# A change to a kernel

A Trainium2 kernel in raw Bass. Each change is traced through the code before it is run; then its result is given, and at the end why.

## The inputs

From the reference program:

~~~python
kernel_name = 'mk_seq_postln_d1_jaxref_r8_4fed11'
~~~

The reference program's inputs, by name, type and shape:

~~~text
L0_attn_x: float32 [4, 512, 256]
L0_attn_W_in: float32 [256, 512]
L0_attn_conv_w: float32 [256, 256, 4]
L0_attn_conv_b: float32 [256]
L0_attn_W_x: float32 [256, 160]
L0_attn_W_dt: float32 [128, 256]
L0_attn_b_dt: float32 [256]
L0_attn_A_log: float32 [256, 16]
L0_attn_D: float32 [256]
L0_attn_W_out: float32 [256, 256]
L0_ffn_w_router: float32 [256]
L0_ffn_wq: float32 [256, 2048]
L0_ffn_bq: float32 [2048]
L0_ffn_wk: float32 [256, 1024]
L0_ffn_bk: float32 [1024]
L0_ffn_wv: float32 [256, 1024]
L0_ffn_bv: float32 [1024]
L0_ffn_wo: float32 [2048, 256]
L0_ffn_w_gate: float32 [256, 1024]
L0_ffn_w_up: float32 [256, 1024]
L0_ffn_w_down: float32 [1024, 256]
L0_ffn_ln1_w: float32 [256]
L0_ffn_ln2_w: float32 [256]
~~~

## The kernel

This version passes the check below. Parts that the changes do not touch are left out, as marked.

~~~python
from contextlib import ExitStack
import numpy as np
import concourse.bass as bass
from concourse import mybir
F32 = mybir.dt.float32
BF16 = mybir.dt.bfloat16
ALU = mybir.AluOpType
ACT = mybir.ActivationFunctionType
AX = mybir.AxisListType
P = 128
HEAD_DIM = 128
N_HEADS = 16
N_KV = 8
CAPACITY = 0.125
ROPE_THETA = 10000.0
LN_EPS = 1e-5
RMS_EPS = 1e-6
# ... lines 18 to 24 stand in the diff
    -24: ("xT0", "xT1"), -23: ("cv0a",), -22: ("cv0b",), -21: ("cv0c",), -20: ("cv0d",), -19: ("cv1a",),
    -18: ("cv1b",), -17: ("cv1c",), -16: ("cv1d",), -13: ("su", "r0", "r1"), -12: ("dt",), -11: ("bc",),
    -10: ("rs", "cr", "dl0", "dl1"), -9: ("s1",), -8: ("s2",), -7: ("s3",), -6: ("s4",), -5: ("s5", "s6"),
    -3: ("du0", "du1"),
}
FIRST_FRONT = ("xT0", "xT1", "cv0a", "cv0b", "cv0c", "cv0d", "cv1a", "cv1b", "cv1c", "cv1d", "su", "dt", "bc",
               "cr", "dl0", "dl1", "rs", "s1", "r0", "r1", "s3")
EARLY = ("xT0", "xT1", "cv0a", "cv0b", "cv0c", "cv0d", "cv1a")
FIRST_BU = ("cv0c", "cv0d")
TAIL_AT = {
    2: ("y0", "y1", "g0", "g1"), 4: ("o0",), 5: ("o1",), 6: ("ls0", "ls1"), 7: ("lp0", "lp1"),
    8: ("la0", "la1"), 9: ("lx0", "lx1", "ld0", "ld1"), 10: ("sb",), 11: ("k0",), 12: ("k1",), 13: ("k2", "k3"),
# ... lines 37 to 59 left out
def block_kernel(nc, x, W_in, conv_w, conv_b, W_x, W_dt, b_dt, A_log, D, W_out, w_router, wq, bq, wk, bk, wv, bv,
                 wo, w_gate, w_up, w_down, ln1_w, ln2_w, inv_freq, out):
    B, L, DM = x.shape
    DIN, NST = A_log.shape
# ... lines 64 to 66 left out
    C = L // P
    KD = DM // P
    K = max(1, int(L * CAPACITY))
    S = B * K
    ST = S // P
    PAD = TAPS - 1
    NCOL = DM + 1
    HQK = N_HEADS + N_KV
# ... lines 75 to 98 left out
        add_rest(("cw", i))
    add_rest("wT")
# ... lines 101 to 107 stand in the diff
        b, n = t // NST, t % NST
        return [(b - 1, piece) for piece in TAIL_AT.get(n, ())] if b >= 1 else []
# ... lines 110 to 160 left out
    with ExitStack() as ctx:
        def sb(name, shape, dt=F32):
            return ctx.enter_context(nc.sbuf_tensor(name, shape, dt))
        def sem(name):
            return ctx.enter_context(nc.semaphore(name))
        bank = [ctx.enter_context(nc.psum_tensor(f"bank{i}", [P, 512], F32)) for i in range(8)]
# ... lines 167 to 176 left out
        def wait_filled(eng, name):
            i, k = fills.at[name]
            eng.wait_ge(filled[i], k + 1)
# ... lines 180 to 184 left out
        ident = sb("ident", [P, P])
        ident16 = sb("ident16", [P, P], BF16)
        ones = sb("ones", [P, P])
        before = sb("before", [P, P])
# ... lines 189 to 207 left out
        front_a, (conv_t, w_in_s, w_inT, spare) = parts("front_a", [(TAPS, KD, DIN), (KD, 2 * DIN), (KD, DM), (KD, DM)])
        conv_x = conv_raw[:].rearrange("p a b -> p (a b)").rearrange("p (t k o) -> p t k o", t=TAPS, k=KD)
        front_b, (pre, sp_e, delta, xsT) = parts("front_b", [(KD, L)] * 4)
# ... lines 211 to 213 left out
        w_out_s = sb("w_out_s", [P, KD, DM])
        NVEC = 5 * KD + N_HEADS + 2 * N_KV
        vec_rows = sb("vec_rows", [NVEC, P])
        vec = sb("vec", [P, NVEC])
# ... lines 218 to 225 stand in the diff
        sin_tab = sb("sin_tab", [P, C, HEAD_DIM])
        copies = [parts(f"copy{i}", [(KD, L)] * 3 + [(C, DM), (KD, L), (C, DM)]) for i in range(2)]
        silu_r, uT, resT, du_rows = ([copies[i][1][j] for i in range(2)] for j in range(4))
        duT, x_rows = copies[0][1][4:]
        dtT = sb("dtT", [P, L])
# ... lines 231 to 250 stand in the diff
        z = sb("z", [P, C, DM])
        compared = z[:].rearrange("p c d -> p (c d)").bitcast(BF16).rearrange("p (c j) -> p c j", c=C)
        stats = sb("stats", [P, C, 6])
# ... lines 254 to 260 stand in the diff
        ranks = sb("ranks", [P, 3, C])
# ... lines 262 to 264 left out
        onehot = sb("onehot", [P, B // 2, C, 2 * K])
# ... lines 266 to 284 left out
        NQK = 4
        qk_raw = state_buf[:, 0:2 * NQK * P].rearrange("p (a b s) -> p a b s", a=NQK, b=2)
        qk_swap = state_buf[:, 2 * NQK * P:4 * NQK * P].rearrange("p (a b s) -> p a b s", a=NQK, b=2)
        probs = y_buf[:, 0:9 * P].rearrange("p (a s) -> p a s", a=3)
        probsT = y_buf[:, 9 * P:15 * P].rearrange("p (a s) -> p a s", a=2)
        x_att = state_buf[:, 0:ST * DM].rearrange("p (t d) -> p t d", t=ST)
# ... lines 291 to 296 stand in the diff
        hT = h_buf[:, ST * DM:].rearrange("p (k s) -> p k s", k=KD)
        in_x = [sem(f"in_x{i}") for i in range(2)]
        in_w = {n: sem(f"in_{n}") for n in ("w_in", "conv0", "conv1", "vec", "w_x", "w_dt", "w_out", "a", "router", "freq",
# ... lines 300 to 302 left out
        a_ready = sem("a_ready")
# ... lines 304 to 318 left out
        delta_ready = sem("delta_ready")
        z_act = sem("z_act")
        z_dve = sem("z_dve")
        bu_filled = sem("bu_filled")
# ... lines 323 to 329 stand in the diff
        g_ready = sem("g_ready")
        var_ready = sem("var_ready")
        rstd_ready = sem("rstd_ready")
        rows_ready = sem("rows_ready")
        x1_ready = sem("x1_ready")
        diag_ready = sem("diag_ready")
        chosen_ready = sem("chosen_ready")
# ... lines 337 to 354 left out
        last_ready = sem("last_ready")
# ... lines 356 to 362 stand in the diff
            def load_x(b):
                if b >= 1:
                    wait_filled(sp, ("xT1", b - 1))
                sp.dma_start(x_rows, x[b].rearrange("(c p) d -> p c d", p=P)).then_inc(in_x[b % 2], 16)
            def load(name, dst, src):
                sp.dma_start(dst, src).then_inc(in_w[name], 16)
            for k in range(KD):
                load(f"conv{k}", conv_raw[:, k, :], conv_w[k * P:(k + 1) * P].rearrange("p i t -> p (i t)"))
            load("w_in", w_in_s, W_in.rearrange("(k p) n -> p k n", p=P))
            load_x(0)
            row = 0
            for v, n in ((conv_b, KD), (b_dt, KD), (D, KD), (ln1_w, KD), (ln2_w, KD), (bq, N_HEADS), (bk, N_KV), (bv, N_KV)):
                load("vec", vec_rows[row:row + n, :], v.rearrange("(r p) -> r p", p=P))
# ... lines 376 to 398 stand in the diff
                    sp.wait_ge(c_staged, 16 * (b + 1))
# ... lines 400 to 431 stand in the diff
            sp.wait_ge(scanned, NU)
# ... lines 433 to 438 stand in the diff
                    sp.dma_start(out[b].rearrange("(c p) d -> p c d", p=P), out_rows[:, b]).then_inc(stored, 16)
            for i in range(2):
                if i == 1:
                    sp.wait_ge(last_ready, 1)
                rows = out[B - 1, 2 * i * P:2 * (i + 1) * P].rearrange("(c p) d -> p c d", p=P)
                sp.dma_start(rows, out_rows[:, B - 1, 2 * i:2 * i + 2]).then_inc(stored, 16)
            sp.wait_ge(stored, 16 * (B + 1))
        @block.tensor
        def _(pe):
# ... lines 448 to 510 left out
            def tail(b, piece):
# ... lines 512 to 535 left out
                elif piece == "pf":
                    pe.wait_ge(chosen_ready, b + 1)
                    mm = pe.matmul(t[:, 0:C], before[:], chosen[:], start=True, stop=True)
                    for w in range(1, C):
                        mm = pe.matmul(t[:, w:C], ones[:], chosen[:, 0:C - w], start=False, stop=True,
                                       skip_group_check=True)
                elif piece == "ga":
# ... lines 543 to 549 stand in the diff
                    for i, tab in enumerate((cos_tab, sin_tab)):
                        for c in range(C):
                            mm = pe.matmul(t[:, i * P:(i + 1) * P], tab[:, c, :], onehot[:, b // 2, c, :],
# ... lines 553 to 578 stand in the diff
                wait_free(pe, name)
# ... lines 580 to 583 left out
            def make_qk(p, j):
                name = ("qk", p, j)
                wait_free(pe, name)
                if j == 0:
                    pe.wait_ge(scanned, NU)
                    pe.wait_ge(in_w["w_qk"], 32)
# ... lines 590 to 596 left out
            def make_v(v):
                p, half = v // 2, v % 2
# ... lines 599 to 606 left out
            for v in range(4):
                o, k0 = v // 2, 2 * (v % 2)
# ... lines 609 to 638 left out
            for piece in EARLY:
                front(1, piece)
                if piece == "cv0b":
                    front(0, "du0")
                    front(0, "du1")
                elif piece in FIRST_BU:
                    turn_bu(FIRST_BU.index(piece))
# ... lines 646 to 653 stand in the diff
                    turn_bu(2 * t + 3)
                for b, piece in fronts(t):
# ... lines 656 to 663 stand in the diff
                elif piece[0] == "v":
# ... lines 665 to 768 left out
        def _(act):
            seq = [0]
            def link(ins):
                seq[0] += 1
                ins.then_inc(act_seq, 1)
                act.wait_ge(act_seq, seq[0])
# ... lines 775 to 779 left out
            def front(b, piece):
# ... lines 781 to 817 left out
                elif piece == "bc":
                    if b >= 1:
                        wait_filled(act, ("cr", b - 1))
# ... lines 821 to 830 left out
                elif piece == "s1":
                    wait_drained(act, ("dl0", b))
                    if b == 0:
                        for h in range(KD):
                            wait_drained(act, (f"dl{h}", 0))
                            link(act.activation(delta[:, h, :], pre[:, h, :], ACT.Abs))
                            act.activation(sp_e[:, h, :], delta[:, h, :], ACT.Exp, scale=-1.0).then_inc(sp_exp, 1)
# ... lines 838 to 844 stand in the diff
                    if b == 0:
                        for h in range(KD):
                            act.wait_ge(sp_one, h + 1)
                            act.activation(delta[:, h, :], sp_w[:, h, :], ACT.Ln).then_inc(sp_log, 1)
# ... lines 849 to 851 left out
                    act.activation(delta, sp_w, ACT.Ln).then_inc(sp_log, KD)
            def rope_tables():
                half = HEAD_DIM // 2
                act.wait_ge(angles, 1)
                ang = z[:, 0:2, :].rearrange("p a b -> p (a b)").rearrange("p (c f) -> p c f", c=C)
                for tab, f0, sign in ((cos_tab, 0, 1.0), (sin_tab, half, -1.0)):
                    act.activation(tab[:, :, 0:half], ang[:, :, f0:f0 + half], ACT.Sin, scale=sign).then_inc(tables, 1)
                    act.activation(tab[:, :, half:], ang[:, :, f0:f0 + half], ACT.Sin).then_inc(tables, 1)
            def tail(b, piece):
                name = (piece, b)
                if piece in ("o0", "o1"):
                    o = int(piece[-1])
                    if b >= 1:
                        act.wait_ge(x1_ready, 2 * b)
                        act.wait_ge(chosen_ready, b)
                    copy_out(name, flat(z[:, 2 * o:2 * o + 2, :]))
# ... lines 868 to 876 stand in the diff
                    r = K * (b % 2)
                    wait_filled(act, name)
                    drain_done(name, act.activation(sel[r:r + K, b // 2, :], at(name)[r:r + K, 0:NCOL], ACT.Copy))
                elif piece == "cs" and b % 2 == 1:
                    wait_filled(act, name)
# ... lines 882 to 905 stand in the diff
                wait_filled(act, name)
                for k in range(KD):
                    last = act.activation(hT[:, k, p * P:(p + 1) * P], at(name)[:, k * P:(k + 1) * P], ACT.Copy,
                                          scale=vec[:, w + k:w + k + 1])
                drain_done(name, last)
            def exchange(p, j):
                name = ("qk", p, j)
# ... lines 913 to 919 stand in the diff
                for i in range(2):
                    w = BQ + 2 * j + i
                    src = at(name)[:, i * P:(i + 1) * P]
                    act.activation(qk_swap[0:mid, i0 % NQK, i, :], src[mid:, :], ACT.Identity, bias=vec[mid:, w:w + 1])
# ... lines 924 to 926 left out
            def copy_v(v):
                if v == 0:
                    wait_filled(act, ("du1", B - 1))
                copy_out(("v", v), v_rows[:, v // 2, (v % 2) * 512:(v % 2 + 1) * 512])
            for v in range(4):
                o, k = v // 2, 2 * (v % 2)
                for t in range(2):
                    name = ("cw", v)
                    wait_filled(act, name)
                    ins = act.activation(conv_t[:, k + t, :, o * P:(o + 1) * P],
                                         at(name)[:, t * KD * P:(t + 1) * KD * P].rearrange("p (i o) -> p i o", i=KD), ACT.Copy)
# ... lines 938 to 948 stand in the diff
                copy_out(("vc", v), conv_x[:, k:k + 2, j, :], at(("vc", v))[:].rearrange("p (t o) -> p t o", t=2))
            for piece in FIRST_FRONT:
                if piece == "s3":
# ... lines 952 to 954 left out
            front(0, "du0")
# ... lines 956 to 973 stand in the diff
                    front(b, piece)
# ... lines 975 to 990 left out
            scale = float(HEAD_DIM) ** -0.5
            for i in range(N_HEADS + LAG_MIX):
                if i < N_HEADS:
# ... lines 994 to 998 left out
                    act.activation(probs[:, h % 3, 0:P], at(("sc", h))[:, 0:P], ACT.Exp, bias=bias[:, h, 0:1],
                                   scale=scale, accum_out=sums[:, h, 0:1])
# ... lines 1001 to 1017 left out
            for b in range(B):
                act.wait_ge(shift_ready, b + 1)
                act.wait_ge(out_rstd, b + 1)
                for c in range(C if b < B - 1 else 2):
                    ins = act.activation(out_rows[:, b, c, :], total[:, b, c, :], ACT.Identity,
                                         scale=rstd[:, b, c:c + 1], bias=shift[:, b, c:c + 1])
                ins.then_inc(out_ready, 1)
        @block.vector
        def _(dve):
            seq = [0]
            def link(ins):
                seq[0] += 1
                ins.then_inc(dve_seq, 1)
                dve.wait_ge(dve_seq, seq[0])
            def scan(u):
                t, j = u // 2, u % 2
# ... lines 1034 to 1048 stand in the diff
                    for h in range(KD):
                        w, e, v = sp_w[:, h, :], sp_e[:, h, :], pre[:, h, :]
# ... lines 1051 to 1055 left out
                    for h in range(KD):
                        dve.wait_ge(sp_log, h + 1)
                        dve.tensor_tensor(delta[:, h, :], delta[:, h, :], sp_e[:, h, :], ALU.add).then_inc(delta_ready, 1)
                        dve.wait_ge(delta_ready, h + 1)
                        dve.sem_inc(sp_max, 1)
                        dve.wait_ge(u_ready, 1)
                        dve.tensor_tensor(duT[:, h, :], delta[:, h, :], uT[0][:, h, :], ALU.mult).then_inc(du_ready, 1)
# ... lines 1063 to 1066 left out
                elif piece == "s5" and b == 1:
                    dve.wait_ge(sp_max, KD * (b + 1))
                    dve.wait_ge(sp_rest, b)
                    dve.tensor_tensor(delta, delta, sp_e, ALU.add).then_inc(delta_ready, KD)
                elif piece == "s6" and b == 1:
                    dve.wait_ge(delta_ready, KD * (b + 1))
                    dve.wait_ge(u_ready, b + 1)
                    wait_filled(dve, ("du1", b - 1))
                    dve.tensor_tensor(duT, delta, uT[b % 2], ALU.mult).then_inc(du_ready, KD)
            def tail(b, piece):
# ... lines 1077 to 1083 stand in the diff
                                             in1=bank[Y_BANK[o]][:], op0=ALU.mult, op1=ALU.add).then_inc(y_taken, 1)
                elif piece in ("ls0", "ls1"):
                    wait_drained(dve, (f"o{o}", b))
                    layer_norm_stats(z[:, 2 * o:2 * o + 2, :], 2 * o, var_ready)
                elif piece in ("lx0", "lx1"):
                    dve.wait_ge(rows_ready, 2 * b + o + 1)
# ... lines 1090 to 1104 stand in the diff
                                          accum_out=ranks[:, 0, c:c + 1])
                    dve.tensor_scalar(compared[:, c, a:], at(name)[:, a:], score, 0.0, ALU.is_gt, ALU.add,
                                      accum_out=ranks[:, 1, c:c + 1])
                    ins = dve.scalar_tensor_tensor(out=junk[:, 1, a:a + P], in0=at(name)[:, a:a + P], scalar=score,
# ... lines 1109 to 1112 left out
                    drain_done(name, ins)
# ... lines 1114 to 1116 left out
                    dve.tensor_scalar(chosen[:], ranks[:, 2, :], float(K), None, ALU.is_lt).then_inc(chosen_ready, 1)
                    dve.wait_ge(chosen_ready, b + 1)
# ... lines 1119 to 1128 left out
            def layer_norm_stats(rows, first, signal, slot=0):
                chunks = range(first, first + rows.shape[1])
                for c in chunks:
                    ins = dve.bn_stats(stats[:, c, :], rows[:, c - first, :])
                link(ins)
                for c in chunks:
                    ins = dve.bn_aggr(mv[:, slot, c, :], stats[:, c, :])
                ins.then_inc(signal, 1)
            def norm_sum(p):
                for b in (2 * p, 2 * p + 1):
                    wait_drained(dve, ("ga", b))
                dve.tensor_tensor_reduce(h_rows[:, p, :], sel[:, p, 0:DM], sel[:, p, 0:DM], 1.0, 0.0, ALU.mult, ALU.add,
                                         ss[:, p:p + 1]).then_inc(sel_stat, 1)
            def norm_rows(p):
                dve.wait_ge(sel_stat, p + 1)
                dve.wait_ge(sel_rstd, p + 1)
                dve.tensor_scalar(h_rows[:, p, :], sel[:, p, 0:DM], rrms[:, p:p + 1], None, ALU.mult).then_inc(h_ready, 1)
            def rotate(p, j):
                name = ("qk", p, j)
                i0 = p * HQK // 2 + j
                if j == 0:
                    wait_drained(dve, ("cs", 2 * p + 1))
# ... lines 1151 to 1157 stand in the diff
                for i in range(2):
                    w = BQ + 2 * j + i
                    ins = dve.scalar_tensor_tensor(out=qk_raw[:, i0 % NQK, i, :], in0=at(name)[:, i * P:(i + 1) * P],
                                                   scalar=vec[:, w:w + 1], in1=cosT[:, tokens], op0=ALU.add, op1=ALU.mult)
                drain_done(name, ins)
                part = qk_swap[:, i0 % NQK]
                dve.tensor_tensor(part, part, sinT[:, tokens].unsqueeze(1).to_broadcast([P, 2, P]), ALU.mult)\
                   .then_inc(rope_parts, 1)
            half = HEAD_DIM // 2
            dve.wait_ge(consts, N_CONST)
            dve.wait_ge(in_w["freq"], 16)
            ang, turns = (z[:, 2 * i:2 * i + 2, :].rearrange("p a b -> p (a b)").rearrange("p (c f) -> p c f", c=C)
                          for i in range(2))
            for c in range(C):
                for f0 in (0, half):
                    ins = dve.tensor_scalar(ang[:, c, f0:f0 + half], freq[:], token_no[:, c:c + 1], None, ALU.mult)
# ... lines 1174 to 1206 left out
            scale = float(HEAD_DIM) ** -0.5
# ... lines 1208 to 1240 left out
            for p in range(ST):
                ins = dve.tensor_tensor(x_att[:, p, :], x_att[:, p, :], sel[:, p, 0:DM], ALU.subtract)
            link(ins)
            for p in range(ST):
                ins = dve.tensor_scalar(x_att[:, p, :], x_att[:, p, :], gate[:, p, 1:2], None, ALU.mult)
# ... lines 1246 to 1255 left out
            def make_change(p):
                wait_filled(dve, ("dn", p))
                drain_done(("dn", p), dve.scalar_tensor_tensor(
                    out=change[:, p, :], in0=at(("dn", p))[:, 0:DM], scalar=gate[:, p, 1:2], in1=x_att[:, p, :],
                    op0=ALU.mult, op1=ALU.add))
                wait_drained(dve, ("dn", p))
# ... lines 1262 to 1271 stand in the diff
                wait_drained(dve, ("put", i))
                layer_norm_stats(total[:, b, c:c + 2, :], c, out_var, b)
            def make_shift(b, chunks=slice(0, C)):
                dve.scalar_tensor_tensor(out=shift[:, b, chunks], in0=mv[:, b, chunks, 0], scalar=-1.0,
                                         in1=rstd[:, b, chunks], op0=ALU.mult, op1=ALU.mult).then_inc(shift_ready, 1)
# ... lines 1277 to 1304 left out
            for c in range(2, C):
                ins = dve.tensor_scalar(out_rows[:, B - 1, c, :], total[:, B - 1, c, :], mv[:, B - 1, c, 0:1],
                                        rstd[:, B - 1, c:c + 1], ALU.subtract, ALU.mult)
            ins.then_inc(last_ready, 1)
        @block.gpsimd
        def _(pool):
            seq = [0]
            def link(ins):
                seq[0] += 1
                ins.then_inc(pool_seq, 1)
                pool.wait_ge(pool_seq, seq[0])
            def const(ins):
                ins.then_inc(consts, 1)
# ... lines 1318 to 1321 left out
            link(pool.memset(causal[:], 0.0))
            const(pool.affine_select(causal[:], causal[:], [[-1, P]], ALU.is_ge, NEG, base=0, channel_multiplier=1))
            const(pool.affine_select(earlier[:], ones[:], [[-1, P]], ALU.is_gt, 0.0, base=0, channel_multiplier=1))
            const(pool.iota(slot_no[:], [[1, K]], base=0, channel_multiplier=0, allow_small_or_imprecise_dtypes=True))
# ... lines 1326 to 1333 stand in the diff
                if piece == "rs":
# ... lines 1335 to 1341 left out
                elif piece == "s2":
                    pool.wait_ge(sp_exp, KD * (b + 1))
                    pool.tensor_scalar(sp_w, sp_e, 1.0, 1.0, ALU.add, ALU.mult).then_inc(sp_one, KD)
# ... lines 1345 to 1349 left out
                elif piece == "s5" and b > 1:
                    pool.wait_ge(sp_rest, b)
                    pool.wait_ge(sp_max, KD * (b + 1))
                    pool.tensor_tensor(delta, delta, sp_e, ALU.add).then_inc(delta_ready, KD)
                    pool.wait_ge(delta_ready, KD * (b + 1))
                elif piece == "s6" and b > 1:
                    pool.wait_ge(u_ready, b + 1)
# ... lines 1357 to 1367 stand in the diff
                return pool.tensor_tensor(dst, dst, half_pow[:, 0:dst.shape[1]], ALU.pow)
            def rms(count, halves):
                pool.wait_ge(sel_stat, count)
                inv_sqrt(rrms[:, halves], ss[:, halves], RMS_EPS, 1.0 / DM).then_inc(sel_rstd, 1)
# ... lines 1372 to 1378 left out
            def tail(b, piece):
                if piece in ("g0", "g1"):
# ... lines 1381 to 1387 left out
                    pool.tensor_tensor(gT[:, :, tokens], gT[:, :, tokens], silu_r[b % 2][:, :, tokens], ALU.mult).then_inc(g_ready, 1)
                elif piece in ("lp0", "lp1"):
# ... lines 1390 to 1392 left out
                    if b >= 1:
                        pool.wait_ge(rows_ready, 2 * b)
# ... lines 1395 to 1399 left out
                elif piece in ("ld0", "ld1"):
                    o = int(piece[-1])
                    pool.wait_ge(x1_ready, 2 * b + o + 1)
# ... lines 1403 to 1409 stand in the diff
            for t in range(B * NST):
# ... lines 1411 to 1459 left out
~~~

## The check

Each version is built for the chip and then run in the instruction-level simulator with its race detector on. The run must end, and the outputs must be finite and agree with the reference within bounds. A version can fail by a data race, a semaphore race, a deadlock, NaN or inf, wrong values, a read of memory that it has not written, or a refusal by the build. The simulator fills memory that was never written with NaN and refuses most reads of bytes that still belong to an earlier tile.

## Change 1, to the kernel above

~~~diff
--- before.py
+++ after.py
@@ -18,7 +18,6 @@
 ROUND = 1.5 * 2.0**23
 TWO_PI = 2.0 * np.pi
 LAG_TURN, LAG_MIX = 2, 3
-LAG_ADD = 3
 LAG_OUT = (4, 9)
 NEG = -1.0e38
 FRONT_AT = {
@@ -101,7 +100,8 @@
     add_rest("vec")
     for i in range(4):
         add_rest(("vc", i))
-    NPAIR = NST // 2
+    NQ = NST // 4
+    QP = P // 4
     T_LAST = B * NST - 1
     NU = 2 * B * NST
     def tails(t):
@@ -218,8 +218,8 @@
         CB, BDT, DSK, LN1, LN2 = (i * KD for i in range(5))
         BQ = 5 * KD
         BV = BQ + HQK
-        a_exp = sb("a_exp", [P, 2 * KD, NST])
-        a_neg = sb("a_neg", [P, 2 * KD, NPAIR])
+        a_exp = sb("a_exp", [P, 4 * KD, NST])
+        a_neg = sb("a_neg", [P, 4 * KD, NQ])
         router = sb("router", [P, DM])
         freq = sb("freq", [P, HEAD_DIM // 2])
         cos_tab = sb("cos_tab", [P, C, HEAD_DIM])
@@ -231,20 +231,20 @@
         bcT = sb("bcT", [2 * NST, L])
         c_stage = nc.dram_tensor("c_stage", [B, NST, L], F32, kind="Internal").ap()
         b_rows = sb("b_rows", [P, 2, C, NST])
-        fold = sb("fold", [P, P // 2])
-        NDA, NBU, NH, NZ, NCW = 4, 4, 6, 2, 4
+        fold = sb("fold", [P, QP])
+        NDA, NBU, NH, NZ, NCW = 4, 4, 4, 2, 2
+        KB, NDW = 4 * KD, 12
         BU_BANK, Y_BANK = (0, 2, 3, 1), (4, 5)
-        loop_buf = sb("loop_buf", [P, NZ * 2 * C * DM + 2 * 2 * KD * L])
-        zed = loop_buf[:, 0:NZ * 2 * C * DM].rearrange("p (s c k n d) -> p s c k n d", s=NZ, c=C, k=2 * KD, n=2)
-        delta_wide = loop_buf[:, NZ * 2 * C * DM:].rearrange("p (s i l) -> p s i l", s=2, i=2 * KD)
+        Z_ALL = NZ * 4 * C * DM
+        loop_buf = sb("loop_buf", [P, Z_ALL + KB * L])
+        zed = loop_buf[:, 0:Z_ALL].rearrange("p (s c k n d) -> p s c k n d", s=NZ, c=C, k=KB, n=4)
+        delta_wide = [loop_buf[:, Z_ALL + i * L:Z_ALL + (i + 1) * L] for i in range(KB)]
+        delta_wide += [copies[1][0][:, 4 * KD * L + i * L:4 * KD * L + (i + 1) * L] for i in range(NDW - KB)]
         decay = front_a[:, 0:NDA * L].rearrange("p (s l) -> p s l", s=NDA)
         assert TAPS * KD * DIN == NDA * L
-        c_own = sb("c_own", [P, 2 * L])
-        c_wide = [w_inT.rearrange("p k d -> p (k d)"), spare.rearrange("p k d -> p (k d)"), c_own[:, 0:L], c_own[:, L:]]
+        c_wide = [w_inT.rearrange("p k d -> p (k d)"), spare.rearrange("p k d -> p (k d)")]
         state_buf = sb("state", [P, 4 * KD * L])
-        in_buf = state_buf[:].rearrange("p (s j l) -> p s j l", s=4, j=2)
-        in_copy = copies[1][0][:, 4 * KD * L:].rearrange("p (s j l) -> p s j l", s=2, j=2)
-        state = [in_buf[:, i] for i in range(4)] + [in_copy[:, i] for i in range(2)]
+        state = state_buf[:].rearrange("p (s j l) -> p s j l", s=NH, j=2)
         y_buf = state_buf[:, 4 * L:]
         gT_buf = sb("gT", [P, KD * L])
         gT = gT_buf[:].rearrange("p (k l) -> p k l", k=KD)
@@ -254,7 +254,8 @@
         mv = sb("mv", [P, B, C, 2])
         rstd = sb("rstd", [P, B, C])
         shift = sb("shift", [P, B, C])
-        x1 = sb("x1", [P, B * C, NCOL])
+        x1 = sb("x1", [P, C, NCOL])
+        x1_stage = nc.dram_tensor("x1_stage", [B, P, C, DM], F32, kind="Internal").ap()
         junk = sb("junk", [P, 2, L], BF16)
         h_buf = sb("h", [P, ST * DM + KD * S])
         score_diag = sb("score_diag", [P, C, P])
@@ -291,6 +292,7 @@
         gate_s = state_buf[:, ST * DM:ST * DM + 2 * S].rearrange("p (a s) -> p a s", a=2)
         total = loop_buf[:, FC * S:FC * S + B * C * DM].rearrange("p (b c d) -> p b c d", b=B, c=C)
         out_rows = total
+        x1_all = loop_buf[:, HQK * S:HQK * S + B * C * DM].rearrange("p (b c d) -> p b c d", b=B, c=C)
         selT = gT_buf[:].rearrange("p (t l) -> p t l", t=ST)
         change = score_diag[:].rearrange("p a b -> p (a b)").rearrange("p (t d) -> p t d", t=ST)
         h_rows = h_buf[:, 0:ST * DM].rearrange("p (t d) -> p t d", t=ST)
@@ -323,7 +325,9 @@
         weighed = sem("weighed")
         summed = sem("summed")
         y_taken = sem("y_taken")
-        in_delta = [sem(f"in_delta{i}") for i in range(2)]
+        in_delta = [sem(f"in_delta{i}") for i in range(KB)]
+        x1_stored = sem("x1_stored")
+        x1_loaded = sem("x1_loaded")
         c_staged = sem("c_staged")
         in_c = [sem(f"in_c{i}") for i in range(NCW)]
         decay_made = sem("decay_made")
@@ -356,7 +360,7 @@
         stored = sem("stored")
         N_CONST = 11
         def z_count(g, c):
-            return 2 * (c + 1) if g == 0 else C + 2 * C * (g - 1) + 2 * (c + 1)
+            return 4 * (c + 1) if g == 0 else 2 * C + 4 * C * (g - 1) + 4 * (c + 1)
         block = ctx.enter_context(nc.Block())
         @block.sync
         def _(sp):
@@ -376,23 +380,27 @@
                 row += n
             load("w_x", w_x_s[:], W_x.rearrange("(k p) n -> p k n", p=P))
             load("w_dt", w_dt_s[:], W_dt)
-            for i in range(2):
-                load("a", a_exp[i * P // 2:(i + 1) * P // 2, :, :], A_log.rearrange("(k p) n -> p k n", p=P // 2))
+            for i in range(4):
+                load("a", a_exp[i * QP:(i + 1) * QP, :, :], A_log.rearrange("(k p) n -> p k n", p=QP))
             load("freq", freq[:], inv_freq.rearrange("(o n) -> o n", o=1).partition_broadcast(P))
             load("w_out", w_out_s[:], W_out.rearrange("(k p) n -> p k n", p=P))
             load("router", router[:], w_router.rearrange("(o n) -> o n", o=1).partition_broadcast(P))
             load_x(1)
-            def widen_delta(b):
-                if b >= 2:
-                    sp.wait_ge(decay_made, 2 * NST * (b - 1))
-                for h in range(KD):
-                    sp.wait_ge(delta_ready, KD * b + h + 1)
-                    for j in range(2):
-                        for i in range(2):
-                            sp.dma_start(delta_wide[i * P // 2:(i + 1) * P // 2, b % 2, 2 * h + j, :],
-                                         delta[j * P // 2:(j + 1) * P // 2, h, :]).then_inc(in_delta[b % 2], 16)
+            def widen_delta(b, h):
+                sp.wait_ge(delta_ready, KD * b + h + 1)
+                for j in range(4):
+                    slot = KB * b + 4 * h + j
+                    if slot >= NDW:
+                        b0, k0 = (slot - NDW) // KB, (slot - NDW) % KB
+                        sp.wait_ge(decay_made, 2 * NST * b0 + KB * (NQ - 1) + k0 + 1)
+                    for i in range(4):
+                        sp.dma_start(delta_wide[slot % NDW][i * QP:(i + 1) * QP, :],
+                                     delta[j * QP:(j + 1) * QP, h, :]).then_inc(in_delta[4 * h + j], 16)
+            def store_x1(b):
+                sp.wait_ge(rows_ready, 2 * (b + 1))
+                sp.dma_start(x1_stage[b], x1[:, :, 0:DM]).then_inc(x1_stored, 16)
             def widen_c(g):
-                b, m = g // NPAIR, g % NPAIR
+                b, m = g // NQ, g % NQ
                 if m == 0:
                     wait_drained(sp, ("bc", b))
                     sp.dma_start(c_stage[b], bcT[NST:, :]).then_inc(c_staged, 16)
@@ -400,32 +408,39 @@
                 if g == 0:
                     wait_filled(sp, ("vc", 3))
                 if g >= NCW:
-                    sp.wait_ge(weighed, 2 * (g - NCW + 1))
-                for i in range(2):
-                    sp.dma_start(c_wide[g % NCW][i * P // 2:(i + 1) * P // 2, :],
-                                 c_stage[b, 2 * m + i:2 * m + i + 1, :].partition_broadcast(P // 2)).then_inc(in_c[g % NCW], 16)
+                    sp.wait_ge(weighed, 4 * (g - NCW + 1))
+                for i in range(4):
+                    sp.dma_start(c_wide[g % NCW][i * QP:(i + 1) * QP, :],
+                                 c_stage[b, 4 * m + i:4 * m + i + 1, :].partition_broadcast(QP)).then_inc(in_c[g % NCW], 16)
             for g in range(NCW):
                 widen_c(g)
-            widen_delta(0)
+            widen_delta(0, 0)
+            widen_delta(0, 1)
             load_x(2)
-            for g in range(NCW, B * NPAIR - 3):
-                if g % NPAIR == 0:
-                    widen_delta(g // NPAIR)
-                if g == NPAIR:
-                    load_x(3)
+            for g in range(NCW, B * NQ - 2):
+                b, m = g // NQ, g % NQ
                 widen_c(g)
+                if m == 0:
+                    widen_delta(b, 1)
+                elif m == 2 and b >= 1:
+                    store_x1(b - 1)
+                elif m == 3:
+                    if b == 0:
+                        load_x(3)
+                    widen_delta(b + 1, 0)
+            store_x1(B - 2)
             wait_filled(sp, ("r1", B - 1))
             wait_filled(sp, ("du1", B - 1))
-            sp.wait_ge(in_delta[(B - 1) % 2], 16 * 8 * (B // 2))
+            for k in range(KB):
+                sp.wait_ge(in_delta[k], 64 * B)
             sp.wait_ge(sp_max, KD * B)
             sp.wait_ge(du_ready, KD * B)
             sp.wait_ge(res_ready, B)
             load("w_v", w_v, wv.rearrange("(k p) n -> p k n", p=P))
-            widen_c(B * NPAIR - 3)
             load("w_o", w_o, wo.rearrange("(h p) n -> p h n", p=P))
-            widen_c(B * NPAIR - 2)
+            widen_c(B * NQ - 2)
             load("w_dn", w_dn, w_down.rearrange("(f p) n -> p f n", p=P))
-            widen_c(B * NPAIR - 1)
+            widen_c(B * NQ - 1)
             wait_drained(sp, ("o1", B - 2))
             load("w_qk", w_qk[:, :, 0:N_HEADS * HEAD_DIM], wq.rearrange("(k p) n -> p k n", p=P))
             load("w_qk", w_qk[:, :, N_HEADS * HEAD_DIM:], wk.rearrange("(k p) n -> p k n", p=P))
@@ -433,6 +448,9 @@
             sp.wait_ge(weighed, B * NST)
             load("w_gu", w_gu[:, :, 0:FF], w_gate.rearrange("(k p) n -> p k n", p=P))
             load("w_gu", w_gu[:, :, FF:], w_up.rearrange("(k p) n -> p k n", p=P))
+            store_x1(B - 1)
+            sp.wait_ge(x1_stored, 16 * B)
+            sp.dma_start(x1_all, x1_stage.rearrange("b p c d -> p b c d")).then_inc(x1_loaded, 16)
             for b in range(B):
                 sp.wait_ge(out_ready, b + 1)
                 if b < B - 1:
@@ -543,7 +561,7 @@
                     pe.wait_ge(onehot_ready, C * (b + 1))
                     r = K * (b % 2)
                     for c in range(C):
-                        mm = pe.matmul(t[r:r + K, 0:NCOL], onehot[:, b // 2, c, r:r + K], x1[:, C * b + c, :],
+                        mm = pe.matmul(t[r:r + K, 0:NCOL], onehot[:, b // 2, c, r:r + K], x1[:, c, :],
                                        start=(c == 0), stop=(c == C - 1))
                 elif piece == "cs":
                     pe.wait_ge(tables, 4)
@@ -553,26 +571,27 @@
                                            start=(c == 0), stop=(c == C - 1))
                 fill_done(name, mm)
             def turn_bu(u):
-                g, k = u // 4, u % 4
+                g, k = u // KB, u % KB
                 if u >= NBU:
                     pe.wait_ge(scanned, u - NBU + 1)
                 for c in range(C):
                     if k == 0:
                         if g == 0 and c >= C // 2:
-                            pe.wait_ge(z_dve, 2 * (c - C // 2 + 1))
+                            pe.wait_ge(z_dve, 4 * (c - C // 2 + 1))
                         else:
                             pe.wait_ge(z_act, z_count(g, c))
                     mm = turn(bank[BU_BANK[u % NBU]][:, c * P:(c + 1) * P],
                               zed[:, g % NZ, c, k].rearrange("p n d -> p (n d)"))
                 mm.then_inc(bu_filled, 1)
-            def add_states(t):
-                b, m, h = t // NST, t % NST // 2, t % 2
+            def add_states(w):
+                b, m, h = 2 * w // NST, 2 * w % NST // 4, w % 2
                 if m == 0 and b >= 1:
                     pe.wait_ge(y_taken, KD * (b - 1) + h + 1)
-                pe.wait_ge(weighed, t + 1)
-                for j in range(2):
-                    mm = pe.matmul(bank[Y_BANK[h]][j * P // 2:(j + 1) * P // 2, :], fold[:], state[t % NH][:, j, :],
-                                   start=(m == 0), stop=(m == NPAIR - 1))
+                pe.wait_ge(weighed, 2 * w + 2)
+                for j in range(4):
+                    mm = pe.matmul(bank[Y_BANK[h]][j * QP:(j + 1) * QP, :], fold[:],
+                                   state[:, (2 * w + j // 2) % NH, j % 2, :], start=(m == 0), stop=(m == NQ - 1),
+                                   tile_position=(0, j * QP))
                 mm.then_inc(summed, 1)
             def rows_to_T(name, count):
                 p = name[1]
@@ -646,8 +665,8 @@
             for t in range(B * NST):
                 if 2 * t + 2 < NU:
                     turn_bu(2 * t + 2)
-                if t >= LAG_ADD:
-                    add_states(t - LAG_ADD)
+                if t % 2 and t >= 3:
+                    add_states((t - 3) // 2)
                 for b, piece in tails(t):
                     tail(b, piece)
                 if 2 * t + 3 < NU:
@@ -656,8 +675,7 @@
                     front(b, piece)
                 if norms(t) == "ht":
                     rows_to_T(("h1T", 0), 1)
-            for t in range(T_LAST - LAG_ADD + 1, T_LAST + 1):
-                add_states(t)
+            add_states(T_LAST // 2)
             for piece in LAST_TAIL:
                 if piece[0] == "q":
                     make_qk(0, int(piece[1:]))
@@ -838,7 +856,8 @@
                         return
                     wait_drained(act, ("dl1", b))
                     act.wait_ge(du_ready, KD * b)
-                    act.wait_ge(in_delta[(b - 1) % 2], 16 * 8 * ((b + 1) // 2))
+                    for k in range(KB):
+                        act.wait_ge(in_delta[k], 64 * b)
                     link(act.activation(delta, pre, ACT.Abs))
                     act.activation(sp_e, delta, ACT.Exp, scale=-1.0).then_inc(sp_exp, KD)
                 elif piece == "s3":
@@ -868,9 +887,13 @@
                 elif piece in ("la0", "la1"):
                     o = int(piece[-1])
                     act.wait_ge(rstd_ready, 2 * b + o + 1)
+                    if b >= 1:
+                        wait_filled(act, ("ga", b - 1))
+                        act.wait_ge(chosen_ready, b)
+                        act.wait_ge(x1_stored, 16 * b)
                     wait_drained(act, (f"o{o}", b))
                     for c in range(2 * o, 2 * o + 2):
-                        ins = act.activation(x1[:, C * b + c, 0:DM], z[:, c, :], ACT.Identity, scale=rstd[:, 0, c:c + 1],
+                        ins = act.activation(x1[:, c, 0:DM], z[:, c, :], ACT.Identity, scale=rstd[:, 0, c:c + 1],
                                              bias=shift[:, 0, c:c + 1])
                     ins.then_inc(rows_ready, 1)
                 elif piece == "ga":
@@ -882,24 +905,24 @@
                     act.activation(cosT[:, (b // 2) * P:(b // 2 + 1) * P], at(name)[:, 0:P], ACT.Copy)
                     drain_done(name, act.activation(sinT[:, (b // 2) * P:(b // 2 + 1) * P], at(name)[:, P:2 * P], ACT.Copy))
             def make_z(g, c):
-                b, m = g // NPAIR, g % NPAIR
+                b, m = g // NQ, g % NQ
                 if c == 0:
                     for i in range(2):
                         wait_drained(act, (f"du{i}", b))
                     wait_drained(act, ("cr", b))
                     if g >= NZ:
-                        act.wait_ge(bu_filled, 4 * (g - NZ + 1))
-                for i in range(2):
-                    n = 2 * m + i
-                    act.activation(zed[:, g % NZ, c, :, i, :], du_rows[b % 2][:, c, :].rearrange("p (k d) -> p k d", k=2 * KD), ACT.Copy,
+                        act.wait_ge(bu_filled, KB * (g - NZ + 1))
+                for i in range(4):
+                    n = 4 * m + i
+                    act.activation(zed[:, g % NZ, c, :, i, :], du_rows[b % 2][:, c, :].rearrange("p (k d) -> p k d", k=KB), ACT.Copy,
                                    scale=b_rows[:, b % 2, c, n:n + 1]).then_inc(z_act, 1)
             def make_decay(u):
-                b, m, k = u // (2 * NST), u // 4 % NPAIR, u % 4
-                if u % (2 * NST) == 0:
-                    act.wait_ge(in_delta[b % 2], 16 * 8 * (b // 2 + 1))
+                b, m, k = u // (2 * NST), u // KB % NQ, u % KB
+                if m == 0:
+                    act.wait_ge(in_delta[k], 64 * (b + 1))
                 if u >= NDA:
                     act.wait_ge(scanned, u - NDA + 1)
-                act.activation(decay[:, u % NDA, :], delta_wide[:, b % 2, k, :], ACT.Exp,
+                act.activation(decay[:, u % NDA, :], delta_wide[(KB * b + k) % NDW], ACT.Exp,
                                scale=a_neg[:, k, m:m + 1]).then_inc(decay_made, 1)
             def rows_to_T(name, w):
                 p = name[1]
@@ -913,7 +936,7 @@
                 i0 = p * HQK // 2 + j
                 wait_filled(act, name)
                 if i0 == 0:
-                    act.wait_ge(summed, B * NST)
+                    act.wait_ge(summed, B * NST // 2)
                 if i0 >= NQK:
                     act.wait_ge(roped, i0 - NQK + 1)
                 mid = HEAD_DIM // 2
@@ -938,11 +961,11 @@
                 drain_done(name, ins)
             copy_out("wT", flat(w_inT))
             copy_out("vec", vec[:], at("vec")[:, 0:NVEC])
-            act.wait_ge(in_w["a"], 32)
+            act.wait_ge(in_w["a"], 64)
             link(act.activation(a_exp[:], a_exp[:], ACT.Exp))
-            for i in range(2):
-                half = slice(i * P // 2, (i + 1) * P // 2)
-                act.activation(a_neg[half], a_exp[half].rearrange("p k (m n) -> p k m n", n=2)[:, :, :, i], ACT.Copy,
+            for i in range(4):
+                part = slice(i * QP, (i + 1) * QP)
+                act.activation(a_neg[part], a_exp[part].rearrange("p k (m n) -> p k m n", n=4)[:, :, :, i], ACT.Copy,
                                scale=-1.0).then_inc(a_ready, 1)
             for v in range(4):
                 j, k = v // 2, 2 * (v % 2)
@@ -956,18 +979,15 @@
             front(0, "du1")
             make_z(0, 0)
             make_z(0, 1)
-            act.wait_ge(a_ready, 2)
+            act.wait_ge(a_ready, 4)
             make_decay(0)
             make_decay(1)
             front(1, "cv0d")
             for t in range(B * NST):
-                if t % 2 and t < T_LAST:
-                    make_z(t // 2 + 1, C - 1)
+                if t // 4 + 1 < B * NQ:
+                    make_z(t // 4 + 1, t % 4)
                 for u in range(2 * t + 2, min(2 * t + 4, NU)):
                     make_decay(u)
-                if t % 2 == 0 and t < T_LAST - 1:
-                    for c in range(C - 1):
-                        make_z(t // 2 + 1, c)
                 for b, piece in tails(t):
                     tail(b, piece)
                 for b, piece in fronts(t):
@@ -1034,15 +1054,15 @@
                 dve.wait_ge(bu_filled, u + 1)
                 dve.wait_ge(decay_made, u + 1)
                 if t >= NH and j == 0:
-                    dve.wait_ge(summed, t - NH + 1)
-                dve.tensor_tensor_scan(state[t % NH][:, j, :], decay[:, u % NDA, :], bank[BU_BANK[u % NBU]][:], 0.0,
+                    dve.wait_ge(summed, (t - NH) // 2 + 1)
+                dve.tensor_tensor_scan(state[:, t % NH, j, :], decay[:, u % NDA, :], bank[BU_BANK[u % NBU]][:], 0.0,
                                        ALU.mult, ALU.add).then_inc(scanned, 1)
             def make_z(c):
                 for i in range(2):
                     wait_drained(dve, (f"du{i}", 0))
                 wait_drained(dve, ("cr", 0))
-                for i in range(2):
-                    dve.tensor_scalar(zed[:, 0, c, :, i, :], du_rows[0][:, c, :].rearrange("p (k d) -> p k d", k=2 * KD), b_rows[:, 0, c, i:i + 1], None,
+                for i in range(4):
+                    dve.tensor_scalar(zed[:, 0, c, :, i, :], du_rows[0][:, c, :].rearrange("p (k d) -> p k d", k=KB), b_rows[:, 0, c, i:i + 1], None,
                                       ALU.mult).then_inc(z_dve, 1)
             def front(b, piece):
                 if piece == "s3" and b == 0:
@@ -1077,7 +1097,7 @@
                 o = int(piece[-1]) if piece[-1].isdigit() else 0
                 name = (piece, b)
                 if piece in ("y0", "y1"):
-                    dve.wait_ge(summed, NST * (b + 1) - 1 + o)
+                    dve.wait_ge(summed, NST // 2 * (b + 1) - 1 + o)
                     if b >= 1:
                         wait_filled(dve, ("o1", b - 1))
                     dve.scalar_tensor_tensor(out=gT[:, o, :], in0=uT[b % 2][:, o, :], scalar=vec[:, DSK + o:DSK + o + 1],
@@ -1090,15 +1110,15 @@
                     if b == 0:
                         dve.wait_ge(in_w["router"], 16)
                     for c in range(2 * o, 2 * o + 2):
-                        ins = dve.tensor_tensor_reduce(junk[:, c % 2, (c // 2) * DM:(c // 2 + 1) * DM], x1[:, C * b + c, 0:DM],
-                                                       router[:], 1.0, 0.0, ALU.mult, ALU.add, x1[:, C * b + c, DM:DM + 1])
+                        ins = dve.tensor_tensor_reduce(junk[:, c % 2, (c // 2) * DM:(c // 2 + 1) * DM], x1[:, c, 0:DM],
+                                                       router[:], 1.0, 0.0, ALU.mult, ALU.add, x1[:, c, DM:DM + 1])
                     ins.then_inc(x1_ready, 1)
                 elif piece in ("k0", "k1", "k2", "k3"):
                     c = o
                     name = ("sb", b)
                     wait_filled(dve, name)
                     dve.wait_ge(x1_ready, 2 * (b + 1))
-                    score = x1[:, C * b + c, DM:DM + 1]
+                    score = x1[:, c, DM:DM + 1]
                     a = c * P
                     if c:
                         dve.tensor_scalar(compared[:, c, 0:a], at(name)[:, 0:a], score, 0.0, ALU.is_ge, ALU.add,
@@ -1151,7 +1171,7 @@
                 dve.wait_ge(swapped, i0 + 1)
                 wait_filled(dve, name)
                 if i0 == 0:
-                    dve.wait_ge(summed, B * NST)
+                    dve.wait_ge(summed, B * NST // 2)
                 if i0 >= NQK:
                     dve.wait_ge(roped, i0 - NQK + 1)
                 tokens = slice(p * P, (p + 1) * P)
@@ -1262,10 +1282,12 @@
                 dve.sem_inc(change_ready, 1)
             def add_up(i):
                 b, c = i // 2, 2 * (i % 2)
+                if i == 0:
+                    dve.wait_ge(x1_loaded, 16)
                 wait_filled(dve, ("put", i))
                 src = at(("put", i))[:].rearrange("p (c d) -> p c d", c=2)
                 drain_done(("put", i), dve.scalar_tensor_tensor(
-                    out=total[:, b, c:c + 2, :], in0=x1[:, 2 * i:2 * i + 2, 0:DM], scalar=2.0, in1=src,
+                    out=total[:, b, c:c + 2, :], in0=x1_all[:, b, c:c + 2, :], scalar=2.0, in1=src,
                     op0=ALU.mult, op1=ALU.add))
             def sum_up(i):
                 b, c = i // 2, 2 * (i % 2)
@@ -1326,8 +1348,12 @@
             const(pool.iota(token_no[:], [[P, C]], base=0, channel_multiplier=1, allow_small_or_imprecise_dtypes=True))
             const(pool.memset(half_pow[:], -0.5))
             const(pool.memset(sums[:], 0.0))
-            link(pool.affine_select(fold[:], ones[:, 0:P // 2], [[-1, P // 2]], ALU.is_equal, 0.0, base=0, channel_multiplier=1))
-            const(pool.affine_select(fold[:], fold[:], [[-1, P // 2]], ALU.not_equal, 1.0, base=-P // 2, channel_multiplier=1))
+            link(pool.affine_select(fold[:], ones[:, 0:QP], [[-1, QP]], ALU.is_equal, 0.0, base=0, channel_multiplier=1))
+            for i in range(1, 4):
+                ins = pool.affine_select(fold[:], fold[:], [[-1, QP]], ALU.not_equal, 1.0, base=-i * QP, channel_multiplier=1)
+                if i < 3:
+                    link(ins)
+            const(ins)
             const(pool.memset(ranks[:, 0, 0:1], 0.0))
             pool.memset(xT[:, :, 0:PAD], 0.0).then_inc(conv_pad, 1)
             def front(b, piece):
@@ -1357,11 +1383,11 @@
                     wait_filled(pool, ("du1", b - 1))
                     pool.tensor_tensor(duT, delta, uT[b % 2], ALU.mult).then_inc(du_ready, KD)
             def weigh(t):
-                g, h = t // 2, t % 2
-                if h == 0:
-                    pool.wait_ge(in_c[g % NCW], 32 * (g // NCW + 1))
+                g = t // 4
+                if t % 4 == 0:
+                    pool.wait_ge(in_c[g % NCW], 64 * (g // NCW + 1))
                 pool.wait_ge(scanned, 2 * t + 2)
-                pool.tensor_tensor(state[t % NH], state[t % NH], c_wide[g % NCW].unsqueeze(1).to_broadcast([P, 2, L]),
+                pool.tensor_tensor(state[:, t % NH], state[:, t % NH], c_wide[g % NCW].unsqueeze(1).to_broadcast([P, 2, L]),
                                    ALU.mult).then_inc(weighed, 1)
             def inv_sqrt(dst, var, eps, scale=1.0):
                 link(pool.tensor_scalar(dst, var, scale, eps, ALU.mult, ALU.add))
@@ -1403,7 +1429,7 @@
                     if b >= 1:
                         wait_filled(pool, ("sb", b - 1))
                     for c in range(2 * o, 2 * o + 2):
-                        pool.tensor_scalar(score_diag[:, c, :], ident[:], x1[:, C * b + c, DM:DM + 1], 1.0,
+                        pool.tensor_scalar(score_diag[:, c, :], ident[:], x1[:, c, DM:DM + 1], 1.0,
                                            ALU.mult, ALU.mult).then_inc(diag_ready, 1)
             for piece in FIRST_FRONT:
                 front(0, piece)
~~~

### Trace

1. Diff in order.
- `LAG_ADD` goes; `NPAIR` becomes `NQ = NST // 4`, with `QP` = 32.
- `a_exp`, `a_neg`, `fold` change to quarter blocks.
- NH 6→4, NCW 4→2, KB = 8, NDW = 12. `loop_buf`, `zed`, `delta_wide`, `c_wide`, `state` are laid out again and `c_own` goes.
- `x1` holds one batch, staged through DRAM `x1_stage` and reloaded into `x1_all`. New semaphores are `in_delta[8]`, `x1_stored`, `x1_loaded`.
- `z_count`, which PE's `turn_bu` uses; SP: the loads of a, `widen_delta(b, h)`, `store_x1`, `widen_c`, and a new order.
- PE: `ga`, `turn_bu`, `add_states(w)`.
- ACT: waits in s1 and la, `make_z`, `make_decay`, and when `make_z` is called in the loop.
- DVE: waits on `summed`, `make_z`, x1 indices, `add_up`. Pool: `fold`, `weigh`, ld.
- `FRONT_AT` and `fronts` are not touched.

2. Sizes. With NST = 16, C = 4, L = 512, DM = 256, KD = 2, B = 4, a batch has NQ·KB = 32 units = 2·NST. `Z_ALL` = 2·4·4·256 = 8192 and the zed split gives 8192/(2·4·8·4) = 32 = d. `loop_buf` is 8192 + 4096 = 12288 words. `x1_all` spans 24·256 = 6144 to 10240, inside it. The tail of `copies[1]` is 2·KD·L = 4L words, enough for slots 8 to 11.

3. Is channel/state indexing consistent? Unit k = 4h+j holds channels 128h+32j+d, and partition i·32+d holds state 4m+i. `widen_delta` copies `delta[j*QP..., h, :]` into each quarter. `a_neg` takes n = 4m+i with A_log channel 32k+d. `zed` is (k, n, d), and `c_stage[b, 4m+i]` goes to quarter i. All agree. `fold` gets ones at p = q, q+32, q+64, q+96.

4. `add_states(w)`: w = 0 takes units 0..3 in state slots 0,0,1,1, h = 0, rows 0, 32, 64, 96 of bank 4. w = 1 takes k = 4..7, h = 1, bank 5. w = 31 gives b = 3, m = 3, h = 1. M = 32 outputs start at legal column tiles. The start flag at m = 0 clears only the written quadrant of the bank, as the Trainium skill's PSUM page states, so four quarters do not disturb one another. Calls: t = 3..63 odd give w = 0..30, then 31, so `summed` ends at 32 = `B * NST // 2`.

5. State reuse. The scan at t = 4 waits summed ≥ 1 (w = 0 covers t = 0, 1), and t = 5 also waits for 1. PE at t = 5 runs `turn_bu(12)`, needing scanned 9, hence t = 4 and summed 1, already issued at t = 3. The middle case t = 21: unit 40 belongs to t = 20, needing summed 9, w = 8, issued at t = 19. No cycle here. y0 of b waits 8(b+1)−1, which is w = 8b+6, h = 0; correct.

6. Delta slots. Batch 1 h = 0 uses slots 8..11, free. h = 1 uses 12..15 mod 12 = 0..3 after decay_made ≥ 25..28, the last reads of k 0..3 in batch 0. Batch 2 h = 0 uses slots 4..7 after 29..32. Can two batches' increments mix on `in_delta[k]`? s1 of batch b waits 64b on all eight before `delta` is rewritten, and `delta_ready` follows that. Ordered.

7. C rows. `widen_c(2)` waits weighed 4, the end of group 0. Four DMAs give 64, matching Pool's `64 * (g // NCW + 1)`. The next fill of the same semaphore comes only after weighing. The wait closes it.

8. x1. la of batch b waits filled ga(b−1), chosen_ready b and x1_stored 16b before overwriting. SP stores batches 0 and 1 at g = 6 and 10, batch 2 after the loop, batch 3 after the weighed wait. The reload follows stored 64 and weighed 64, so zed and delta reads there are over. `add_up(0)` waits x1_loaded. Other late views of `loop_buf` are in lines left out.

9. Space: loop_buf +16384, a_exp +256, fold −128, c_own −8·L = −4096, x1 −12·257·4 = −12336, so +80 bytes. The full total cannot be formed.

10. ACT's z timing: when is the first z of a new batch made, and are its du rows ready? The loop begins each t with `if t // 4 + 1 < B * NQ: make_z(t // 4 + 1, t % 4)`. At t = 0 this is make_z(1, 0), batch 0, drained earlier. At t = 4 it is make_z(2, 0), waiting bu_filled 8, which PE gives around t = 2. At t = 12 it is make_z(4, 0): b = 4 // 4 = 1, m = 0, c = 0. It runs `wait_drained(act, (f"du{i}", b))` for ("du0", 1) and ("du1", 1).

11. Who drains ("du0", 1), and when? `FRONT_AT` has `-3: ("du0", "du1")`, relative to the batch's first turn 16b, so t = 13 for b = 1. ACT's preamble calls `front(0, "du0")` and `front(0, "du1")` immediately before `make_z(0, 0)`, so ACT's `front` has work for that piece, most naturally the copy out of the bank. In the loop, `for b, piece in fronts(t)` comes after `make_z` in each trip. ACT would issue that copy at the end of t = 13, but it stands at the top of t = 12 waiting for it.

12. Does another reading of the offset save it? The old loop made z of group 8b at even t with t // 2 + 1 = 8b, t = 16b−2, one trip after the −3 slot; that fits exactly. The new loop needs it at t = 16b−4, one trip before. `fronts` itself and the body of ACT's du branch are in lines left out; escape would need the slot at 16b−5 or earlier, or a drain by another engine. PE can fill the du banks: at t = 13 its `turn_bu(28)` and `turn_bu(29)` need scanned 25 and 26, and ACT has made decays up to unit 25 by t = 11. So the fill is not missing; only the drain behind ACT's own wait is.

13. What follows? With ACT held, decay 26 is never made, DVE stops at scan 26, PE stops at its next turn, and weigh and SP stop behind them. cr(1), at −10, is t = 6 and harmless. s6 at −5 is t = 11, before the wait.

14. Weighing. Index maps, counts, slot reuse and the x1 staging all close on printed lines. The new `make_z` cadence moves the first z of a batch from 16b−2 to 16b−4, while du stays at 16b−3 on the same in-order stream. That stop is independent of timing and comes first, at t = 12. Smaller doubts are the hidden aliases of `loop_buf` and 80 bytes of space. The forecast is a deadlock, with ACT waiting on its own later copy.

Verdict before the run: it deadlocks (chance of passing: 12 in 100).

### Result

The version deadlocked.

~~~text
DeadlockException: Deadlock detected!
simulate(): machine quiescent with 8 timeline(s) still parked — deadlock:
  Core 0: DVE waits for ACT, ACT waits for DVE.
  Core 0: DVE is stuck at I-3902 (EventSemaphore, just before kernel.py:1058): decay_made (Sem171) is 26 and must be >= 27. ACT I-2727 (Activation, kernel.py:925) would add 1, but comes 6 instructions after I-2720, where ACT is stuck; 101 more instructions would add to it.
  Core 0: ACT is stuck at I-2720 (EventSemaphore, just before kernel.py:917): drained7 (Sem115) is 17 and must be >= 19. DVE I-4063 (TensorScalarPtr, kernel.py:1128) would add 1, but comes 104 instructions after I-3902, where DVE is stuck; 31 more instructions would add to it.
  Core 0: PE is stuck at I-812 (EventSemaphore, just before kernel.py:467): drained7 (Sem115) is 17 and must be >= 18. ACT I-2732 (Activation, kernel.py:795) would add 1, but comes 9 instructions after I-2720, where ACT is stuck; 31 more instructions would add to it.
  Core 0: PL is stuck at I-5092 (TensorTensor, kernel.py:1390): scanned (Sem150) is 26 and must be >= 28. DVE I-3903 (TensorScalarPtr, kernel.py:1058) would add 1, but comes 1 instruction after I-3902, where DVE is stuck; 101 more instructions would add to it.
  Core 0: SP is stuck at I-172 (DMACopy, kernel.py:397): decay_made (Sem171) is 26 and must be >= 27. ACT I-2727 (Activation, kernel.py:925) would add 1, but comes 6 instructions after I-2720, where ACT is stuck; 101 more instructions would add to it.
~~~

## Trying a fix

Steps 10 and 11 name the fault: at t = 12 ACT's `make_z(4, 0)` is I-2720 at line 917, wanting drained7 19 against 17, while DVE lacks decay 27. A repair must place a batch's first z after t = 16b-3; retiming z keeps the bank order.

~~~diff
--- before.py
+++ after.py
@@ -986,5 +986,9 @@
             for t in range(B * NST):
                 if t // 4 + 1 < B * NQ:
-                    make_z(t // 4 + 1, t % 4)
+                    if (t // 4 + 1) % NQ:
+                        make_z(t // 4 + 1, t % 4)
+                    elif t % 4 >= C // 2:
+                        for c in range(2 * (t % 4) - C, 2 * (t % 4) - C + 2):
+                            make_z(t // 4 + 1, c)
                 for u in range(2 * t + 2, min(2 * t + 4, NU)):
                     make_decay(u)
~~~

For a new batch, chunks 0 and 1 now come at t = 16b-2 and chunks 2 and 3 at t = 16b-1, after the copies at 16b-3 and in the order that `z_count` assumes. PE first needs them at t = 16b-1, so no new cycle appears. SP's late waits also close by count. The remaining risk is a second fault behind this one: left-out aliases of `loop_buf` or `copies`, or the x1 staging. A pass is more likely than not. Chance of passing: 73 in 100.

The patched version passed the check.

The run bears out that z of a new batch must follow its du copies; the patched version was not run on a chip. The patch cures the fault and gives up only the even spread: at each new batch, two chunks fall in each of two turns. "A repair must place a batch's first z after t = 16b-3" is too strong, since du could move earlier instead, as step 12 allows.

## Why change 1 failed

The rule comes from the code: ACT runs one in-order stream, so a wait placed in front of the copy that raises its count can never end. A chip would hang too.

In the earlier kernel the first `make_z` of batch 1 came at t = 14, after the du pieces at the end of t = 13. That one turn of distance was all that protected these lines, and the fill of du by PE rested on it as well.

The trace in hindsight. Steps 10 and 11 decided it, with the right cause and turn. The end of step 12 does not hold: "So the fill is not missing; only the drain behind ACT's own wait is". ACT wants drained7 at 19, while PE is parked until it reaches 18. ACT's own I-2732, nine instructions behind its wait, would add to it. PE's helper is in lines left out, but by these counts PE has not yet made the fill that ACT's wait needs, so fill and drain are both absent. Step 13 is false in "PE stops at its next turn": `turn_bu(28)` and `turn_bu(29)` need scanned 25 and 26, and it stands at 26; PE is parked on drained7 instead. That ACT drains du rested on left-out lines; the pass with z moved behind du supports it. The space doubt is settled, since the version built, and the doubts about `loop_buf` and the x1 staging are settled for the check by the pass of the patched version.

To carry over. When a change moves work between turns of a software-pipelined loop, recompute for each batch's first use the turn and the place within the turn of the wait and of the piece it waits for, on the same engine, and check also whether that piece's fill depends on drains behind the wait.
